# A change to a kernel

A Trainium2 kernel in Tile for eight cores. Each change is traced through the code before it is run; then its result is given, and at the end why.

## The inputs

From the reference program:

~~~python
kernel_name = 'mk_recurrent_d1_jaxref_r8_442af5'
~~~

The reference program's inputs, by name, type and shape, before any split over the cores:

~~~text
L0_attn_x: bfloat16 [2, 1024, 512]
L0_attn_Wq: bfloat16 [512, 512]
L0_attn_Wkv: bfloat16 [512, 256]
L0_attn_Wo: bfloat16 [512, 512]
L0_attn_bo: bfloat16 [512]
L0_ffn_gate_w: bfloat16 [1376, 512]
L0_ffn_up_w: bfloat16 [1376, 512]
L0_ffn_down_w: bfloat16 [512, 1376]
L0_ffn_gate_a: bfloat16 [16, 512]
L0_ffn_gate_b: bfloat16 [1376, 16]
L0_ffn_up_a: bfloat16 [16, 512]
L0_ffn_up_b: bfloat16 [1376, 16]
L0_ffn_down_a: bfloat16 [16, 1376]
L0_ffn_down_b: bfloat16 [512, 16]
~~~

## The kernel

This version passes the check below.

~~~python
from contextlib import ExitStack
import concourse.bass as bass
import concourse.tile as tile
from concourse import mybir
BF = mybir.dt.bfloat16
F16 = mybir.dt.float16
F32 = mybir.dt.float32
ALU = mybir.AluOpType
ACTF = mybir.ActivationFunctionType
AX = mybir.AxisListType
PSUM = bass.MemoryType.PSUM
D = 512
HID = 1376
SH = HID // 8
RANK = 16
NT = 11
SBW = 2 * 4 * SH + NT * 64
SHIFT = 152.0
EPS = 1e-5
FFN_SLOTS = (2, 3, 4) + tuple(range(6, 18))
GROUPS = [list(range(8))]
def input_shard_spec():
    return {}
def hw(t):
    return 128 if t < 10 else HID - 1280
def kernel(tc: tile.TileContext, ins: dict, outs: list) -> None:
    nc = tc.nc
    ins = {k: v[:] for k, v in ins.items()}
    x = ins["L0_attn_x"]
    out = outs[0][:]
    pid = nc.partition_id()
    c = pid % 4
    b = pid // 4
    with (
        tc.tile_pool(name="const", bufs=1) as cp,
        tc.tile_pool(name="work", bufs=2) as wp,
        tc.tile_pool(name="pp", bufs=8) as pp,
        tc.tile_pool(name="ps_s", bufs=3, space=PSUM) as ps_s,
        tc.tile_pool(name="ps_a", bufs=1, space=PSUM) as ps_a,
        tc.tile_pool(name="ps_m", bufs=1, space=PSUM) as ps_m,
        tc.manual_schedule(),
    ):
        ve, ac, gp, pe = nc.vector, nc.scalar, nc.gpsimd, nc.tensor
        xown = cp.tile([128, 2, 512], BF, name="xown")
        xv = x.rearrange("b (t i f) d -> b f i t d", t=2, i=128, f=4)
        nc.sync.dma_start(out=xown[:, 0, :], in_=xv[bass.ds(b, 1), bass.ds(c, 1), :, 0, :])
        ac.dma_start(out=xown[:, 1, :], in_=xv[bass.ds(b, 1), bass.ds(c, 1), :, 1, :])
        wkv = cp.tile([128, 4, 256], BF, name="wkv")
        nc.sync.dma_start(out=wkv[:], in_=ins["L0_attn_Wkv"].rearrange("(k p) n -> p k n", p=128))
        wq = cp.tile([128, 4, 512], BF, name="wq")
        gub = cp.tile([86, 2, 2, 16], BF, name="gub")
        gua = cp.tile([112, 2, 2, 512], BF, name="gua")
        dwa = cp.tile([80, HID], BF, name="dwa")
        db = cp.tile([64, 16], BF, name="db")
        ones_f = cp.tile([128, 128], F32, name="ones_f")
        zz = cp.tile([128, 512], BF, name="zz")
        ve.memset(ones_f[:], 1.0)
        ve.memset(zz[:], 0.0)
        ident_f = cp.tile([128, 128], F32, name="ident_f")
        rowi = cp.tile([128, 1], F32, name="rowi")
        gp.affine_select(
            out=ident_f[:], in_=ones_f[:], pattern=[[-1, 128]], compare_op=ALU.is_equal,
            fill=0.0, base=0, channel_multiplier=1,
        )
        for g in range(4):
            gp.iota(
                rowi[32 * g : 32 * g + 32, :], pattern=[[0, 1]], base=0, channel_multiplier=1,
                allow_small_or_imprecise_dtypes=True,
            )
        gp.memset(gua[64:96, :, :, :], 0.0)
        wo = cp.tile([128, 4, 512], BF, name="wo")
        bo = cp.tile([1, 512], BF, name="bo")
        def fsl(n):
            return ins[n][bass.ds(pid * SH, SH), :].rearrange("(f p) d -> p f d", p=86)
        nc.sync.dma_start(out=wq[:], in_=ins["L0_attn_Wq"].rearrange("(k p) n -> p k n", p=128))
        for a, n in enumerate(("gate", "up")):
            nc.sync.dma_start(out=gub[:, a, :, :], in_=fsl(f"L0_ffn_{n}_b"))
        for a, n in enumerate(("gate", "up")):
            nc.sync.dma_start(out=gua[0:86, a, :, :], in_=fsl(f"L0_ffn_{n}_w"))
            nc.sync.dma_start(out=gua[96:112, a, :, :], in_=ins[f"L0_ffn_{n}_a"].unsqueeze(1).to_broadcast([16, 2, 512]))
        nc.sync.dma_start(out=db[:], in_=ins["L0_ffn_down_b"][bass.ds(pid * 64, 64), :])
        for f in range(2):
            for r0, r1, src in (
                (0, 64, ins["L0_ffn_down_w"][bass.ds(pid * 64, 64), :]),
                (64, 80, ins["L0_ffn_down_a"]),
            ):
                nc.sync.dma_start(
                    out=dwa[r0:r1, f * 688 : f * 688 + 688].rearrange("p (r s) -> p r s", r=8),
                    in_=src.rearrange("p (r f s) -> f p r s", r=8, f=2)[f],
                )
        id16 = cp.tile([128, 128], F16, name="id16")
        idb = cp.tile([128, 128], BF, name="idb")
        rgu = cp.tile([112, 2, 2, 86], BF, name="rgu")
        rdn = cp.tile([80, 64], BF, name="rdn")
        onec = cp.tile([128, 1], BF, name="onec")
        gsend = cp.tile([128, 2], BF, name="gsend")
        onesb = cp.tile([1, 128], BF, name="onesb")
        epst = cp.tile([128, 1], F32, name="epst")
        mrow = cp.tile([128, 4, 32], F32, name="mrow")
        ve.memset(epst[:], EPS)
        for g in range(4):
            gp.iota(
                mrow[32 * g : 32 * g + 32, :, :], pattern=[[1, 4], [4, 32]], base=-g, channel_multiplier=-4,
                allow_small_or_imprecise_dtypes=True,
            )
        ve.memset(rgu[64:96, :, :, :], 0.0)
        wkvv = wkv[:].rearrange("p k (h g a e) -> p k h g a e", h=2, g=4, a=2)
        wk2 = cp.tile([128, 4, 4, 2, 16], BF, name="wk2")
        wv2 = cp.tile([128, 4, 2, 4, 16], BF, name="wv2")
        wq2 = cp.tile([128, 4, 4, 4, 2, 16], BF, name="wq2")
        wqv = wq[:].rearrange("p k (g h r e) -> p k h r g e", g=4, h=2, r=4)
        vaug = cp.tile([128, 2, 8, 4, 32], F16, name="vaug")
        vz = vaug[:].rearrange("p b j g e -> p (b j g) e")
        gp.memset(vz[:, :, 16:32], 0.0)
        gp.memset(vz[:, :, 16:17], 1.0)
        tab = cp.tile([128, 2, 5], F32, name="tab")
        sel = cp.tile([128, 2, 5], F32, name="sel")
        m4 = cp.tile([128, 4, 32], BF, name="m4")
        mask = cp.tile([128, 32], BF, name="mask")
        selv = cp.tile([128, 64], F16, name="selv")
        own, nown, e16, qb, qm = ([sel[:, h, i : i + 1] for h in range(2)] for i in range(5))
        half = (b, 1 - b)
        xnT = cp.tile([128, 4, 256], F16, name="xnT")
        kT = [[cp.tile([128, 4, 128], F16, name=f"kT{h}{q}") for q in range(2)] for h in range(2)]
        qT = [[cp.tile([128, 4, 128], F16, name=f"qT{h}{t}") for t in range(2)] for h in range(2)]
        stats = cp.tile([128, 2, 6], F32, name="stats")
        mv = cp.tile([128, 2, 2], F32, name="mv")
        sd = cp.tile([128, 2], F32, name="sd")
        rs = cp.tile([128, 2], F32, name="rs")
        kb = cp.tile([128, 2], F32, name="kb")
        kvs = cp.tile([128, 2, 2, 4, 32], F16, name="kvs")
        kraw = [cp.tile([128, 4, 8, 32], F16, name=f"kraw{t}") for t in range(2)]
        vraw = [cp.tile([128, 4, 8, 32], F16, name=f"vraw{t}") for t in range(2)]
        def busy(n, pool=ps_m, tag="m"):
            pz = pool.tile([128, 512], F32, name="pz", tag=tag)
            for _ in range(n):
                pe.matmul(pz[:], zz[:, 0:128], zz[:], start=True, stop=True)
        def place_wq():
            for h in range(2):
                for rep in range(4):
                    ve.tensor_copy(wq2[:, :, rep, :, bass.ds(half[h], 1), :].squeeze(3), wqv[:, :, h, rep])
        send = cp.tile([128, SBW], BF, name="send")
        wgu = cp.tile([128, 8, 2, 8, 86], BF, name="wgu")
        wdn = cp.tile([128, 8, NT, 64], BF, name="wdn")
        wguf = wgu[:].rearrange("p a f r s -> p a (f r s)")
        def prep_bt():
            pb = ps_s.tile([128, 4, 86], F32, name="mb", tag="S")
            for a in range(2):
                for f in range(2):
                    pe.matmul(
                        pb[96:112, 2 * a + f, :], gub[:, a, f, :], idb[0:86, 0:86], start=True, stop=True,
                        tile_position=(0, 96),
                    )
            ac.copy(rgu[96:112].rearrange("p a f s -> p (a f) s"), pb[96:112])
        def prep_bd():
            pb = ps_s.tile([128, 64], F32, name="mbd", tag="S")
            pe.matmul(pb[64:80], db[:], idb[0:64, 0:64], start=True, stop=True, tile_position=(0, 64))
            ac.copy(rdn[64:80], pb[64:80])
        def prep_gu(f):
            pw = ps_s.tile([128, 8, 128], F32, name="mw", tag="S")
            for a in range(2):
                for k in range(4):
                    pe.matmul(
                        pw[:, 4 * a + k, 0:86], gua[:, a, f, k * 128 : k * 128 + 128], rgu[:, a, f, :],
                        start=True, stop=True,
                    )
            ac.copy(
                send[:, 4 * SH * f : 4 * SH * (f + 1)].rearrange("p (a s) -> p a s", a=8), pw[:, :, 0:86]
            )
        def prep_dn():
            pd = ps_s.tile([128, 16, 64], F32, name="md", tag="S")
            for t in range(NT):
                m = hw(t)
                pe.matmul(pd[0:m, t, :], dwa[:, 128 * t : 128 * t + m], rdn[:], start=True, stop=True)
            ve.tensor_scalar(
                send[:, 8 * SH : SBW - 64], pd[:, 0:10].rearrange("p t d -> p (t d)"), 0.5, None, op0=ALU.mult
            )
            ve.tensor_scalar(send[0:96, SBW - 64 : SBW], pd[0:96, 10, :], 0.5, None, op0=ALU.mult)
        warm = cp.tile([128, 1], F32, name="warm")
        ve.tensor_copy(id16[:], ident_f[:])
        ve.tensor_copy(idb[:], ident_f[:])
        ve.tensor_copy(selv[:], id16[:, bass.ds(b * 64, 64)])
        ve.tensor_copy(rdn[0:64], idb[0:64, 0:64])
        ve.memset(send[96:128, SBW - 64 : SBW], 0.0)
        ve.tensor_scalar(tab[:, 0, 0:1], rowi[:], 16.0, None, op0=ALU.is_lt)
        ve.tensor_scalar(tab[:, 1, 0:1], rowi[:], 16.0, None, op0=ALU.is_ge)
        ve.tensor_scalar(tab[:, 0, 2:3], rowi[:], 16.0, None, op0=ALU.is_equal)
        ve.tensor_scalar(tab[:, 1, 2:3], rowi[:], 0.0, None, op0=ALU.is_equal)
        ve.tensor_scalar(tab[:, :, 1:2], tab[:, :, 0:1], -0.5, None, op0=ALU.mult)
        ve.tensor_scalar(tab[:, :, 3:4], tab[:, :, 2:3], -SHIFT, None, op0=ALU.mult)
        ve.tensor_scalar(tab[:, :, 4:5], tab[:, :, 2:3], -1.0, 1.0, op0=ALU.mult, op1=ALU.add)
        busy(8)
        def ln(t):
            ve.bn_stats(stats[:, t, :], xown[:, t, :])
            ve.bn_aggr(mv[:, t, :], stats[:, t, :])
            ac.activation(sd[:, t : t + 1], mv[:, t, 1:2], ACTF.Sqrt, bias=epst[:])
            if t == 0:
                for h in range(2):
                    ve.tensor_copy(sel[:, h : h + 1, :], tab[:, bass.ds(half[h], 1), :])
            ve.reciprocal(rs[:, t : t + 1], sd[:, t : t + 1])
            xn = wp.tile([128, 512], F16, name="xn")
            ve.tensor_scalar(
                xn[:], xown[:, t, :], mv[:, t, 0:1], rs[:, t : t + 1], op0=ALU.subtract, op1=ALU.mult
            )
            pt = ps_s.tile([128, 4, 128], F16, name="mt", tag="S")
            for k in range(4):
                pe.transpose(pt[:, k, :], xn[:, k * 128 : k * 128 + 128], id16[:])
            return pt
        def kv_mm(t, a):
            w = (wk2, wv2)[a]
            p_ = ps_s.tile([128, 128], F32, name="mk", tag="S")
            for k in range(4):
                pe.matmul(
                    p_[:], w[:, k].rearrange("p a b e -> p (a b e)"), xnT[:, k, 128 * t : 128 * t + 128],
                    start=k == 0, stop=k == 3,
                )
            (ac.copy if t else ve.tensor_copy)(kvs[:, a, t].rearrange("p j s -> p (j s)"), p_[:])
        pt0 = ln(0)
        pt1 = ln(1)
        ac.activation(warm[:], sd[:, 1:2], ACTF.Exp, scale=-1.0)
        for h in range(2):
            ve.tensor_copy(wk2[:, :, :, bass.ds(half[h], 1), :].squeeze(3), wkvv[:, :, h, :, 0, :])
        ve.tensor_copy(xnT[:, :, 0:128], pt0[:])
        for h in range(2):
            ve.tensor_copy(wv2[:, :, h, :, :], wkvv[:, :, h, :, 1, :])
        kv_mm(0, 0)
        kv_mm(0, 1)
        ve.tensor_copy(rgu[0:86].rearrange("p a f s -> p (a f) s"), idb[0:86, 0:86].unsqueeze(1).to_broadcast([86, 4, 86]))
        place_wq()
        ve.tensor_copy(xnT[:, :, 128:256], pt1[:])
        ve.tensor_scalar(m4[:], mrow[:], 0.0, None, op0=ALU.is_ge)
        ve.tensor_copy(mask[:].unsqueeze(1), m4[:, bass.ds(c, 1), :])
        ve.memset(onesb[:], 1.0)
        ve.memset(onec[:], 1.0)
        ve.memset(gsend[:], 0.0)
        qraw = cp.tile([128, 4, 128], F16, name="qraw")
        pqs = []
        def q_mm(t):
            if t == 0:
                pq = ps_a.tile([128, 4, 128], F32, name="mq0", tag="O")
            else:
                pq = ps_m.tile([128, 4, 128], F32, name="mq", tag="m")
            for rep in range(4):
                for k in range(4):
                    pe.matmul(
                        pq[:, rep, :], wq2[:, k, rep].rearrange("p g z e -> p (g z e)"),
                        xnT[:, k, 128 * t : 128 * t + 128], start=k == 0, stop=k == 3,
                    )
            if t == 0:
                ac.activation(qT[0][t][:], pq[:], ACTF.Identity, bias=qb[0], scale=qm[0])
                pqs.append(pq)
            else:
                ve.tensor_copy(qraw[:], pq[:])
        stack = ExitStack()
        landing = [kraw[0][:], vraw[0][:], wgu[:], kraw[1][:], vraw[1][:], wdn[:]]
        cc = stack.enter_context(tc.collective(replica_groups=GROUPS, shared_outs=landing, sems=7))
        def cast(n, dst, src, pattern):
            inc = cc.remote_dma_broadcast_einops(dst, src, remote_sem=cc.sems[n], repeat=pattern)
            return lambda: cc.wait_inc(cc.sems[n], inc, acquire=[dst])
        def cast_kv(t):
            return [cast(2 * t + a, (kraw, vraw)[a][t][:], kvs[:, a, t], "R p j s -> S p j R s") for a in range(2)]
        def cast_gu(f):
            return cast(
                4 + f, wgu[:, :, f], send[:, 4 * SH * f : 4 * SH * (f + 1)].rearrange("p (a s) -> p a s", a=8),
                "R p a s -> S p a R s",
            )
        def cast_dn():
            return cast(
                6, wdn[:], send[:, 8 * SH :].rearrange("p (t d) -> p t d", d=64), "R p t d -> S p R t d"
            )
        lands = cast_kv(0)
        q_mm(0)
        prep_bt()
        prep_gu(0)
        lands.append(cast_gu(0))
        kv_mm(1, 0)
        kv_mm(1, 1)
        prep_bd()
        prep_gu(1)
        lands += cast_kv(1)
        lands.append(cast_gu(1))
        def k_recv(h, q):
            eng = gp if q or h else ve
            if q == 0:
                ve.tensor_scalar(
                    kb[:, h : h + 1], kraw[0][:, 0, 4 * h, 0:1], nown[h], e16[h], op0=ALU.mult, op1=ALU.add
                )
            eng.tensor_scalar(
                kT[h][q][:].rearrange("p j (c s) -> p j c s", c=4),
                kraw[q][:, :, 4 * h : 4 * h + 4, :], own[h], kb[:, h : h + 1], op0=ALU.mult, op1=ALU.add,
            )
        def v_recv(q):
            pv = ps_m.tile([128, 2, 4, 64], F32, name="mvv", tag="m")
            for h in range(2):
                for jj in range(4):
                    pe.matmul(
                        pv[:, h, jj, :], vraw[q][:, jj, 4 * h : 4 * h + 4, :].rearrange("p c s -> p (c s)"),
                        selv[:], start=True, stop=True,
                    )
            for h in range(2):
                ve.tensor_copy(
                    vaug[:, h, 4 * q : 4 * q + 4, :, 0:16], pv[:, h].rearrange("p j (g e) -> p j g e", g=4)
                )
        def load_rest():
            gp.memset(wo[:, :, 0:1], 0.0)
            gp.memset(bo[:, 0:1], 0.0)
            for gl in range(2):
                for h in range(2):
                    nc.sync.dma_start(
                        out=wo[64 * gl : 64 * gl + 64, 2 * h : 2 * h + 2, :],
                        in_=ins["L0_attn_Wo"].rearrange("(gp gl h p) d -> gl h p gp d", gp=2, gl=2, h=2, p=64)[gl, h],
                    )
            nc.sync.dma_start(out=bo[:], in_=ins["L0_attn_bo"].unsqueeze(0))
        pending, late = [], []
        hid = cp.tile([128, NT + 1, 256], BF, name="hid")
        g2 = cp.tile([128, 2, 512], F32, name="g2")
        good = cp.tile([128, 4, 4, 4], F32, name="good")
        gsum = cp.tile([128, 2], F32, name="gsum")
        gall = cp.tile([128, 8, 2], BF, name="gall")
        goodn = cp.tile([1, 1], mybir.dt.int32, name="goodn")
        ctxT = [cp.tile([128, 4, 128], BF, name=f"ctx{t}") for t in range(2)]
        def ffn_up(tt):
            ts = slice(128 * tt, 128 * tt + 128)
            for u0 in range(0, NT, 2):
                nu = min(2, NT - u0)
                m = hw(u0)
                pg = ps_m.tile([128, 2, 2, 128], F32, name="mg", tag="m")
                for a in (1, 0):
                    for u in range(nu):
                        for k in range(4):
                            o = 128 * (u0 + u)
                            pe.matmul(
                                pg[0:m, a, u, :], wguf[:, 4 * a + k, o : o + m], xnT[:, k, ts],
                                start=k == 0, stop=k == 3,
                            )
                    if a == 1:
                        yield
                sb = wp.tile([128, 2, 2, 128], F32, name="sb")
                ve.tensor_copy(sb[0:m, :, 0:nu], pg[0:m, :, 0:nu])
                def post(u0=u0, nu=nu, m=m, sb=sb):
                    th = wp.tile([128, 2, 128], F32, name="th")
                    ac.activation(th[0:m, 0:nu], sb[0:m, 0, 0:nu], ACTF.Tanh, scale=0.5)
                    gu = wp.tile([128, 2, 128], F32, name="gu")
                    gp.tensor_tensor(gu[0:m, 0:nu], sb[0:m, 0, 0:nu], sb[0:m, 1, 0:nu], op=ALU.mult)
                    late.append(lambda: ve.scalar_tensor_tensor(
                        hid[0:m, u0 : u0 + nu, ts], th[0:m, 0:nu], 1.0, gu[0:m, 0:nu], op0=ALU.add, op1=ALU.mult
                    ))
                pending.append(post)
                yield
        def ffn_down(t):
            pf = ps_m.tile([128, 512], F32, name="mf", tag="m")
            for u in range(NT):
                m = hw(u)
                pe.matmul(
                    pf[:].rearrange("p (r d) -> p r d", r=8),
                    hid[0:m, u, t * 128 : t * 128 + 128],
                    wdn[0:m, :, u, :],
                    start=u == 0, stop=u == NT - 1,
                )
                if u % 2 and u < 10:
                    yield
            sb = wp.tile([128, 512], F32, name="sb2")
            (ac.copy if t else ve.tensor_copy)(sb[:], pf[:])
            def post():
                th = wp.tile([128, 512], F32, name="th2")
                ac.activation(th[:], sb[:], ACTF.Tanh, scale=0.5)
                late.append(lambda: ve.scalar_tensor_tensor(
                    g2[:, t, :], th[:], 1.0, sb[:], op0=ALU.add, op1=ALU.mult
                ))
            pending.append(post)
            yield
        every = [[cp.tile([128, 8, 256], BF, name=f"every{t}{q}") for q in range(2)] for t in range(2)]
        def wo_mm(t, us, first, last):
            if first:
                pos[t] = (ps_s if t else ps_m).tile([128, 512], F32, name="mo", tag="S" if t else "m")
                pe.matmul(pos[t][:], onesb[:], bo[:], start=True, stop=False)
            for u in us:
                pe.matmul(pos[t][:], ctxT[t][:, u, :], wo[:, u, :], start=False, stop=last and u == us[-1])
        pos = {}
        def finish(t, again=False):
            y = wp.tile([128, 512], F32, name="y")
            yo = wp.tile([128, 512], BF, name="yo")
            last = t == 1 and not again
            outs_ = [e[:] for e in every[t]] + ([gall[:]] if last else [])
            with tc.collective(replica_groups=GROUPS, shared_outs=outs_, sems=len(outs_)) as cc:
                incs = []
                if last:
                    ve.tensor_scalar(good[:], good[:], 0.0, None, op0=ALU.is_equal)
                    ve.tensor_reduce(gsum[:, 0:1], good[:].rearrange("p a b c -> p (a b c)"), axis=AX.X, op=ALU.add)
                    ve.tensor_copy(gsend[:, 0:1], gsum[:, 0:1])
                    ginc = cc.remote_dma_broadcast_einops(
                        gall[:], gsend[:], remote_sem=cc.sems[2], repeat="R p f -> S p R f"
                    )
                if not last:
                    ve.scalar_tensor_tensor(y[:], pos[t][:], 0.5, g2[:, t], op0=ALU.mult, op1=ALU.mult)
                for q in range(2):
                    qs = slice(256 * q, 256 * q + 256)
                    if last:
                        ve.scalar_tensor_tensor(y[:, qs], pos[t][:, qs], 0.5, g2[:, t, qs], op0=ALU.mult, op1=ALU.mult)
                    ve.tensor_tensor(yo[:, qs], y[:, qs], xown[:, t, qs], op=ALU.add)
                    incs.append(cc.remote_dma_broadcast_einops(
                        every[t][q][:], yo[:, qs], remote_sem=cc.sems[q], repeat="R p f -> S p R f"
                    ))
                for q in range(2):
                    cc.wait_inc(cc.sems[q], incs[q], acquire=[every[t][q][:]])
                if last:
                    cc.wait_inc(cc.sems[2], ginc, acquire=[gall[:]])
            for q in range(2):
                qs = slice(256 * q, 256 * q + 256)
                for bb in range(2):
                    (nc.sync if bb == 0 or t == 0 else nc.scalar).dma_start(
                        out=out[bb].rearrange("(t i c) d -> t i c d", t=2, i=128, c=4)[t][:, :, qs],
                        in_=every[t][q][:, 4 * bb : 4 * bb + 4, :],
                    )
        def sets_of(t):
            d = 4 * t
            out = []
            for h in range(2):
                out += [[(h, d, 0, 0)], [(h, d + 1, 32, 0), (h, d + 3, 96, 384)]]
                if h == 0:
                    out.append([(0, d + 2, 64, 0), (1, d + 2, 64, 256)])
                out += [[(h, j, 0, 0)] for j in range(d)]
            return out
        sets = [(t, ps) for t in range(2) for ps in sets_of(t)]
        left = {(t, h): 4 + 4 * t for t in range(2) for h in range(2)}
        Os = {}
        def scores(st):
            t, ps = st
            S = [ps_s.tile([128, 2, 512], F32, name="S", tag="S") for _ in range(2)]
            for h, j, i0, c0 in ps:
                n = 128 - i0
                for g in range(4):
                    pe.matmul(
                        S[g // 2][:, g % 2, c0 : c0 + 4 * n].rearrange("p (r n) -> p r n", r=4),
                        kT[h][j // 4][32 * g : 32 * g + 32, j % 4, :],
                        qT[h][t][32 * g : 32 * g + 32, :, i0:128],
                        start=True, stop=True,
                    )
            return S
        def expo(st, S):
            P = pp.tile([128, 2, 512], BF, name="P")
            ac.activation(P[:], S[:], ACTF.Exp, scale=0.25)
            return P
        def masks(st, P, eng2):
            t, ps = st
            for u, (h, j, i0, c0) in enumerate(ps):
                n = 128 - i0
                if j >= 4 * t:
                    dv = P[:, :, c0 : c0 + 4 * n].rearrange("p g (r n) -> p g r n", r=4)[:, :, :, 0:32]
                    (eng2 if u else ve).tensor_tensor(
                        dv, dv, mask[:].unsqueeze(1).unsqueeze(1).to_broadcast([128, 2, 4, 32]), op=ALU.mult
                    )
        def pv(t, part, Ps):
            h, j, i0, c0 = part
            full = 4 + 4 * t
            if left[t, h] == full:
                Os[t, h] = ps_a.tile([128, 4, 128], F32, name="O", tag="O")
            O, n = Os[t, h], 128 - i0
            for g in range(4):
                pe.matmul(
                    O[32 * g : 32 * g + 32, :, i0:128], vaug[:, h, j, g, :],
                    Ps[g // 2][:, g % 2, c0 : c0 + 4 * n].rearrange("p (r n) -> p r n", r=4),
                    start=left[t, h] == full, stop=left[t, h] == 1, tile_position=(0, 32 * g),
                )
            left[t, h] -= 1
            return left[t, h] == 0
        def norm_copy(t, h):
            osb = wp.tile([128, 4, 128], BF, name="osb")
            if (t, h) == (1, 1):
                ac.copy(osb[:, 0:2], Os[t, h][:, 0:2])
                ve.tensor_copy(osb[:, 2:4], Os[t, h][:, 2:4])
            else:
                ve.tensor_copy(osb[:], Os[t, h][:])
            return t, h, osb
        def norm_div(nm):
            t, h, osb = nm
            tp = ps_a.tile([128, 6, 128], BF, name="tp", tag="O")
            pt, pc = tp[:, 0:4], tp[:, 4:6]
            for r in range(4):
                pe.transpose(pt[:, r, :], osb[:, r, :], idb[:])
            R = wp.tile([128, 4, 4], F32, name="R")
            ptv = pt.rearrange("p r (g e) -> p r g e", g=4)
            L = wp.tile([128, 4, 4], F32, name="L")
            ve.tensor_scalar(L[:], ptv[:, :, :, 16], 2.0**-104, None, op0=ALU.max)
            ve.reciprocal(R[:], L[:])
            cq = wp.tile([128, 4, 4, 16], BF, name="cq")
            ve.tensor_tensor(
                cq[:].rearrange("p g r e -> p r g e"), ptv[:, :, :, 0:16],
                R[:].unsqueeze(3).to_broadcast([128, 4, 4, 16]), op=ALU.mult,
            )
            W = wp.tile([128, 4, 4], F32, name="W")
            gp.tensor_scalar(W[:], R[:], 2.0**-120, 2.0**102, op0=ALU.max, op1=ALU.min)
            gp.tensor_tensor(good[:, 2 * t + h], W[:], R[:], op=ALU.subtract)
            return t, h, cq, pc
        def norm_ctx(nm):
            t, h, cq, pc = nm
            for u in range(2):
                pe.transpose(pc[:, u, :], cq[:, 2 * u : 2 * u + 2].rearrange("p g r e -> p (g r e)"), idb[:])
            ve.tensor_copy(ctxT[t][:, 2 * h : 2 * h + 2, :], pc)
        def fill1():
            yield from ffn_up(0)
            yield from ffn_down(0)
            up1 = ffn_up(1)
            yield next(up1)
            yield next(up1)
            wo_mm(0, range(1), True, False)
            yield
            wo_mm(0, range(1, 4), False, True)
            finish(0)
            yield
            yield from up1
            yield from ffn_down(1)
        def exact():
            pos4 = cp.tile([128, 4], F32, name="pos4")
            cown = cp.tile([128, 1], F32, name="cown")
            later = cp.tile([128, 4, 4, 32], F32, name="later")
            gp.iota(pos4[:], pattern=[[1, 4]], base=0, channel_multiplier=0, allow_small_or_imprecise_dtypes=True)
            ve.tensor_copy(cown[:], pos4[:, bass.ds(c, 1)])
            gp.iota(
                later[:], pattern=[[128, 4], [1, 4], [4, 32]], base=0, channel_multiplier=-4,
                allow_small_or_imprecise_dtypes=True,
            )
            ve.tensor_scalar(later[:], later[:], cown[:], -1e30, op0=ALU.is_gt, op1=ALU.mult)
            lat = later[:].rearrange("p j f i -> p (j f i)")
            for t in range(2):
                w = 512 * (t + 1)
                for h in range(2):
                    cq = wp.tile([128, 4, 4, 16], BF, name="cq")
                    for g in range(4):
                        for r in range(4):
                            S = ps_s.tile([128, 1024], F32, name="Sx", tag="S")
                            for q in range(t + 1):
                                pe.matmul(
                                    S[:, 512 * q : 512 * q + 512], qT[h][t][32 * g : 32 * g + 32, r, :],
                                    kT[h][q][32 * g : 32 * g + 32].rearrange("p j n -> p (j n)"),
                                    start=True, stop=True,
                                )
                            ss = wp.tile([128, 1024], F32, name="ss")
                            if t:
                                ve.tensor_copy(ss[:, 0:512], S[:, 0:512])
                            ve.tensor_tensor(ss[:, w - 512 : w], S[:, w - 512 : w], lat, op=ALU.add)
                            mx = wp.tile([128, 2], F32, name="mx")
                            ve.tensor_reduce(mx[:, 0:1], ss[:, 0:w], axis=AX.X, op=ALU.max)
                            ve.tensor_scalar(mx[:, 1:2], mx[:, 0:1], -0.25, None, op0=ALU.mult)
                            px = wp.tile([128, 1024], BF, name="px")
                            ls = wp.tile([128, 2], F32, name="ls")
                            ac.activation(
                                px[:, 0:w], ss[:, 0:w], ACTF.Exp, bias=mx[:, 1:2], scale=0.25, accum_out=ls[:, 0:1]
                            )
                            ve.reciprocal(ls[:, 1:2], ls[:, 0:1])
                            tx = ps_s.tile([128, 8, 128], BF, name="tx", tag="S")
                            for j in range(w // 128):
                                pe.transpose(tx[:, j, :], px[:, 128 * j : 128 * j + 128], idb[:])
                            pxT = wp.tile([128, 8, 128], BF, name="pxT")
                            ve.tensor_copy(pxT[:, 0 : w // 128], tx[:, 0 : w // 128])
                            ox = ps_a.tile([128, 16], F32, name="ox", tag="O")
                            for j in range(w // 128):
                                pe.matmul(
                                    ox[:], pxT[:, j, :], vaug[:, h, j, g, 0:16], start=j == 0, stop=j == w // 128 - 1
                                )
                            ve.tensor_scalar(cq[:, g, r, :], ox[:], ls[:, 1:2], None, op0=ALU.mult)
                    pcx = ps_a.tile([128, 2, 128], BF, name="pcx", tag="O")
                    for u in range(2):
                        pe.transpose(pcx[:, u, :], cq[:, 2 * u : 2 * u + 2].rearrange("p g r e -> p (g r e)"), idb[:])
                    ve.tensor_copy(ctxT[t][:, 2 * h : 2 * h + 2, :], pcx[:])
                wo_mm(t, range(4), True, True)
                finish(t, again=True)
        prep_dn()
        lands.append(cast_dn())
        for land in lands:
            land()
        stack.close()
        k_recv(0, 0)
        k_recv(1, 0)
        f1 = fill1()
        def flush(q):
            for f in q:
                f()
            q.clear()
        def between(n):
            if n == 0:
                q_mm(1)
                k_recv(0, 1)
                k_recv(1, 1)
                for h in range(2):
                    gp.tensor_scalar(qT[h][1][:], qraw[:], qm[h], qb[h], op0=ALU.mult, op1=ALU.add)
            elif n == 1:
                v_recv(0)
                busy(1, ps_a, "O")
            elif n == 3:
                load_rest()
            elif n == 5:
                v_recv(1)
        todo, old, nm, stage = [], None, None, 0
        other = []
        def do_pv():
            nonlocal nm, stage
            while todo:
                t, part, Ps = todo.pop(0)
                if pv(t, part, Ps):
                    nm, stage = norm_copy(t, part[0]), 1
                    break
        for n, st in enumerate(sets):
            S = scores(st)
            P0 = expo(st, S[0])
            if n == 0:
                ve.tensor_scalar(qT[1][0][:], pqs[0][:], qm[1], qb[1], op0=ALU.mult, op1=ALU.add)
            if stage == 3:
                norm_ctx(nm)
            if old is not None:
                for P in old[1]:
                    masks(old[0], P, gp if n > 3 else ve)
            flush(pending)
            P1 = expo(st, S[1])
            if n == 2:
                do_pv()
            between(n)
            if n in FFN_SLOTS:
                next(f1, None)
            if stage == 3:
                stage = 0
                do_pv()
            elif stage == 2:
                nm = norm_div(nm)
            if n in FFN_SLOTS:
                next(f1, None)
            if old is not None:
                (t, ps), Ps = old
                for part in ps:
                    (other if part[0] != ps[0][0] else todo).append((t, part, Ps))
                if ps[0][:2] == (1, 4 * t):
                    todo.extend(other)
                    other.clear()
                if stage != 2 and n != 1:
                    do_pv()
            flush(late)
            stage += stage > 0
            old = (st, (P0, P1))
        flush(pending)
        flush(late)
        todo.append((1, old[0][1][0], old[1]))
        do_pv()
        next(f1, None)
        next(f1, None)
        nm = norm_div(nm)
        for _ in f1:
            flush(pending)
            flush(late)
        flush(pending)
        wo_mm(1, range(2), True, False)
        norm_ctx(nm)
        flush(late)
        wo_mm(1, range(2, 4), False, True)
        finish(1)
        pgc = ps_a.tile([1, 16], F32, name="gc", tag="O")
        pe.matmul(pgc[:], onec[:], gall[:].rearrange("p r f -> p (r f)"), start=True, stop=True)
        ve.tensor_reduce(gsum[0:1, 1:2], pgc[:], axis=AX.X, op=ALU.add)
        ve.tensor_copy(goodn[:], gsum[0:1, 1:2])
        total = nc.values_load(goodn[:], min_val=0, max_val=8 * 128 * 64)
        with tc.If(total < 8 * 128 * 64):
            exact()
~~~

## The check

Each version is built for the chip and then run in the instruction-level simulator with its race detector on. The run must end, and the outputs must be finite and agree with the reference within bounds. A version can fail by a data race, a semaphore race, a deadlock, NaN or inf, wrong values, a read of memory that it has not written, or a refusal by the build. The simulator fills memory that was never written with NaN and refuses most reads of bytes that still belong to an earlier tile. Tile gives a tile its slot at its first write; tiles of one tag take their slots in the order in which the code first writes them, while other ready work may be reordered; a deadlock over slots is found when the kernel is built.

## Change 1, to the kernel above

~~~diff
--- before.py
+++ after.py
@@ -78,16 +78,6 @@
         for a, n in enumerate(("gate", "up")):
             nc.sync.dma_start(out=gua[0:86, a, :, :], in_=fsl(f"L0_ffn_{n}_w"))
             nc.sync.dma_start(out=gua[96:112, a, :, :], in_=ins[f"L0_ffn_{n}_a"].unsqueeze(1).to_broadcast([16, 2, 512]))
-        nc.sync.dma_start(out=db[:], in_=ins["L0_ffn_down_b"][bass.ds(pid * 64, 64), :])
-        for f in range(2):
-            for r0, r1, src in (
-                (0, 64, ins["L0_ffn_down_w"][bass.ds(pid * 64, 64), :]),
-                (64, 80, ins["L0_ffn_down_a"]),
-            ):
-                nc.sync.dma_start(
-                    out=dwa[r0:r1, f * 688 : f * 688 + 688].rearrange("p (r s) -> p r s", r=8),
-                    in_=src.rearrange("p (r f s) -> f p r s", r=8, f=2)[f],
-                )
         id16 = cp.tile([128, 128], F16, name="id16")
         idb = cp.tile([128, 128], BF, name="idb")
         rgu = cp.tile([112, 2, 2, 86], BF, name="rgu")
@@ -176,6 +166,19 @@
                 send[:, 8 * SH : SBW - 64], pd[:, 0:10].rearrange("p t d -> p (t d)"), 0.5, None, op0=ALU.mult
             )
             ve.tensor_scalar(send[0:96, SBW - 64 : SBW], pd[0:96, 10, :], 0.5, None, op0=ALU.mult)
+        def load_down():
+            gp.memset(dwa[:, 0:1], 0.0)
+            gp.memset(dwa[:, 688:689], 0.0)
+            nc.sync.dma_start(out=db[:], in_=ins["L0_ffn_down_b"][bass.ds(pid * 64, 64), :])
+            for f in range(2):
+                for r0, r1, src in (
+                    (0, 64, ins["L0_ffn_down_w"][bass.ds(pid * 64, 64), :]),
+                    (64, 80, ins["L0_ffn_down_a"]),
+                ):
+                    nc.sync.dma_start(
+                        out=dwa[r0:r1, f * 688 : f * 688 + 688].rearrange("p (r s) -> p r s", r=8),
+                        in_=src.rearrange("p (r f s) -> f p r s", r=8, f=2)[f],
+                    )
         warm = cp.tile([128, 1], F32, name="warm")
         ve.tensor_copy(id16[:], ident_f[:])
         ve.tensor_copy(idb[:], ident_f[:])
@@ -190,13 +193,11 @@
         ve.tensor_scalar(tab[:, :, 3:4], tab[:, :, 2:3], -SHIFT, None, op0=ALU.mult)
         ve.tensor_scalar(tab[:, :, 4:5], tab[:, :, 2:3], -1.0, 1.0, op0=ALU.mult, op1=ALU.add)
         busy(8)
-        def ln(t):
+        def stat(t):
             ve.bn_stats(stats[:, t, :], xown[:, t, :])
             ve.bn_aggr(mv[:, t, :], stats[:, t, :])
             ac.activation(sd[:, t : t + 1], mv[:, t, 1:2], ACTF.Sqrt, bias=epst[:])
-            if t == 0:
-                for h in range(2):
-                    ve.tensor_copy(sel[:, h : h + 1, :], tab[:, bass.ds(half[h], 1), :])
+        def normed(t):
             ve.reciprocal(rs[:, t : t + 1], sd[:, t : t + 1])
             xn = wp.tile([128, 512], F16, name="xn")
             ve.tensor_scalar(
@@ -206,6 +207,7 @@
             for k in range(4):
                 pe.transpose(pt[:, k, :], xn[:, k * 128 : k * 128 + 128], id16[:])
             return pt
+        pkv = {}
         def kv_mm(t, a):
             w = (wk2, wv2)[a]
             p_ = ps_s.tile([128, 128], F32, name="mk", tag="S")
@@ -214,19 +216,28 @@
                     p_[:], w[:, k].rearrange("p a b e -> p (a b e)"), xnT[:, k, 128 * t : 128 * t + 128],
                     start=k == 0, stop=k == 3,
                 )
-            (ac.copy if t else ve.tensor_copy)(kvs[:, a, t].rearrange("p j s -> p (j s)"), p_[:])
-        pt0 = ln(0)
-        pt1 = ln(1)
-        ac.activation(warm[:], sd[:, 1:2], ACTF.Exp, scale=-1.0)
+            pkv[t, a] = p_
+        def kv_evac(t, a):
+            (ac.copy if t or a else ve.tensor_copy)(kvs[:, a, t].rearrange("p j s -> p (j s)"), pkv[t, a][:])
+        stat(0)
+        for h in range(2):
+            ve.tensor_copy(sel[:, h : h + 1, :], tab[:, bass.ds(half[h], 1), :])
+        pt0 = normed(0)
         for h in range(2):
             ve.tensor_copy(wk2[:, :, :, bass.ds(half[h], 1), :].squeeze(3), wkvv[:, :, h, :, 0, :])
         ve.tensor_copy(xnT[:, :, 0:128], pt0[:])
+        kv_mm(0, 0)
+        stat(1)
+        ac.activation(warm[:], sd[:, 1:2], ACTF.Exp, scale=-1.0)
+        ve.tensor_copy(rgu[0:86].rearrange("p a f s -> p (a f) s"), idb[0:86, 0:86].unsqueeze(1).to_broadcast([86, 4, 86]))
         for h in range(2):
             ve.tensor_copy(wv2[:, :, h, :, :], wkvv[:, :, h, :, 1, :])
-        kv_mm(0, 0)
+        kv_evac(0, 0)
         kv_mm(0, 1)
-        ve.tensor_copy(rgu[0:86].rearrange("p a f s -> p (a f) s"), idb[0:86, 0:86].unsqueeze(1).to_broadcast([86, 4, 86]))
+        prep_bt()
         place_wq()
+        kv_evac(0, 1)
+        pt1 = normed(1)
         ve.tensor_copy(xnT[:, :, 128:256], pt1[:])
         ve.tensor_scalar(m4[:], mrow[:], 0.0, None, op0=ALU.is_ge)
         ve.tensor_copy(mask[:].unsqueeze(1), m4[:, bass.ds(c, 1), :])
@@ -269,12 +280,13 @@
                 6, wdn[:], send[:, 8 * SH :].rearrange("p (t d) -> p t d", d=64), "R p t d -> S p R t d"
             )
         lands = cast_kv(0)
+        load_down()
         q_mm(0)
-        prep_bt()
         prep_gu(0)
         lands.append(cast_gu(0))
-        kv_mm(1, 0)
-        kv_mm(1, 1)
+        for a in range(2):
+            kv_mm(1, a)
+            kv_evac(1, a)
         prep_bd()
         prep_gu(1)
         lands += cast_kv(1)
@@ -565,12 +577,12 @@
                     ve.tensor_copy(ctxT[t][:, 2 * h : 2 * h + 2, :], pcx[:])
                 wo_mm(t, range(4), True, True)
                 finish(t, again=True)
-        prep_dn()
-        lands.append(cast_dn())
         for land in lands:
             land()
+        k_recv(0, 0)
+        prep_dn()
+        cast_dn()()
         stack.close()
-        k_recv(0, 0)
         k_recv(1, 0)
         f1 = fill1()
         def flush(q):
~~~

### Trace

1. The hunks, in order.
   - H1 removes from the early `nc.sync` run the load of `db` and the four loads of `dwa`.
   - H2 adds `load_down()`: two one-column `gp.memset`s of `dwa`, then the same five DMAs.
   - H3 splits `ln` into `stat` (`stats`, `mv`, `sd`) and `normed` (`rs`, `xn`, PSUM `mt`, tag S). The `sel` copy leaves the function.
   - H4 adds `pkv`, and H5 first splits `kv_mm` into matmuls (`mk`, tag S) and `kv_evac` (to `kvs`). The (0,1) evacuation moves from Vector to Scalar.
   - H5 reorders the start: `kv_mm(0, 0)` precedes `stat(1)`, `prep_bt()` comes before `place_wq()`, and `normed(1)` comes after `kv_evac(0, 1)`.
   - H6 calls `load_down()` after `cast_kv(0)`, drops the old `prep_bt()`, and pairs `kv_mm(1, a)` with `kv_evac(1, a)`.
   - H7 puts the landing waits and `k_recv(0, 0)` ahead of `prep_dn()` and `cast_dn()()`, all before `stack.close()`.

2. H1 and H2: are `db` and `dwa` still written before their first reads? `db` is read by `prep_bd()` and `dwa` by `prep_dn()`. Program order is `load_down()`, `q_mm(0)`, `prep_gu(0)`, `kv_mm(1, ·)`, `prep_bd()`, and much later `prep_dn()`. Both readers follow the writers in the trace, so each gets a read-after-write dependency on the DMA semaphore. Nothing between the old and new place reads either tile.

3. Coverage of `dwa` [80, 1376]: f=0 writes columns 0..687 and f=1 writes 688..1375, each on rows 0..63 and 64..79. The r=8 view gives 8 × 86 = 688 columns. All 80 rows and 1376 columns are written, so `dwa[:, 1280:1376]` at t=10, m=96, is covered.

4. Could the memsets land on top of the loaded data? `gp.memset(dwa[:, 0:1], 0.0)` overlaps both f=0 DMAs in column 0, and `dwa[:, 688:689]` overlaps both f=1 DMAs in their first column. The memsets are traced first, so every DMA carries a write-after-write wait on the Pool memset. The operand is 80 partitions of bf16 in SBUF starting at partition 0, with byte offsets 0 and 1376, both even. The Trainium skill's SBUF page only asks for a start at a multiple of the element size. The order is closed by the tile dependency.

5. H2 inside the collective: the sync queue issues DMAs with a `pid` offset while remote casts may be in flight. `db` and `dwa` are not in `landing`, and no peer writes them. None of these loads transposes in the crossbar; they are plain strided copies, so the DMA page's transpose hazard beside remote writes is not met. The semaphores of plain DMAs come from Tile and not from `cc.sems`.

6. H3: `stat(0)` writes `mv[:,0]` and `sd[:,0]`; `normed(0)` reads `sd[:, 0:1]` and `mv`. `stat(1)` precedes `normed(1)` by several lines. `sel` is copied from `tab` after all five `tab` columns are written, and before its first readers, `qb[0]` and `qm[0]` in `q_mm(0)`. `warm` reads `sd[:, 1:2]` directly after `stat(1)` writes it. Same-engine reads behind writes in Vector (for instance `mv` after `bn_aggr`) need a semaphore by the Trainium skill's VectorE page, and Tile emits it. No read precedes its write.

7. H4/H5 slots: tag S in `ps_s` has 3 slots, each 4 KiB from `pw` and `S`. First writes in the new order:
   - `mt` for t=0 takes slot 0, `mk` (0,0) slot 1, `mk` (0,1) slot 2.
   - `mb` needs slot 0 again. Its last reader is `ve.tensor_copy(xnT[:, :, 0:128], pt0[:])`, traced earlier.
   - `mt` for t=1 needs slot 1. Its reader is `kv_evac(0, 0)`, traced before `kv_mm(0, 1)`.
   - `mw` for f=0 needs slot 0 once more. Its reader is the `rgu` copy in `prep_bt`, before `normed(1)`.
   - `mk` (1,0) and `mk` (1,1) need the other two slots, freed by `kv_evac(0, 1)` and by the copy of `pt1` into `xnT`.
   - `mbd` needs slot 0, freed by the `send` copy; `mw` f=1 needs the slot of `mk` (1,0), freed by `kv_evac(1, 0)`.
   - `md` needs slot 1, freed by `kv_evac(1, 1)`; the first `S` pair takes the following slots, freed by the `rdn` and `send` copies.
   Each releasing read is traced before the write that wants the slot, so allocation cannot form a cycle.

8. Engine queues against that order. Scalar runs Sqrt 0, Sqrt 1, Exp `warm`, the copy from `mb`, then the evacuation (0,1). Tensor runs transposes 0, `mk` (0,0), `mk` (0,1), `mb`, transposes 1. Vector runs `xnT` half 0, `stat(1)`, `rgu`, `wv2`, evacuation (0,0), `place_wq`, then `normed(1)`. `mk` (0,1) needs `wv2`, which is earlier on Vector. Transposes 1 need `xn` from Vector, which needs Sqrt 1. Every cross wait points backwards, so no queue waits on its own future.

9. Does the earlier `prep_bt()` have its inputs? `gub` is still loaded in the early sync run, and `idb` is written before `busy(8)`. Its output is `rgu[96:112]`. Rows 0..85 come from the moved Vector copy, and rows 64..95 were zeroed by the earlier `ve.memset(rgu[64:96...])`; the copy follows and keeps 86..95 zero. `prep_gu(0)` reads all 112 rows afterwards. The contents equal the earlier version's.

10. Is PSUM held too long in the split evacuation? `pkv[t, a]` keeps the handle and `kv_evac` reads that same tile. Between `kv_mm(0, 0)` and `kv_evac(0, 0)` no new tag-S tile is written. Between `kv_mm(0, 1)` and its evacuation only `mb` is, in slot 0. Neither bank is overwritten early. Scalar reading PSUM into fp16 SBUF is legal; only Scalar's PSUM writes need 4-byte dtypes.

11. H6: `cast_kv(0)` reads `kvs[:, 0, 0]` and `kvs[:, 1, 0]`, both evacuated earlier. `cast_kv(1)` comes after the loop that evacuates (1,0) and (1,1). `xnT[:, :, 128:256]` is written before `kv_mm(1, ·)`. All sources are ready in trace order.

12. H7: does a cross-core cycle arise now that `cast_dn` is sent after waits? The six waits are on `cc.sems[0]`..`[5]`. Each core sends all six of those casts before its first wait: `cast_kv(0)`, `cast_gu(0)`, `cast_kv(1)`, `cast_gu(1)`. None of them depends on a landing. So every core passes the six waits, then sends on `cc.sems[6]`, and then waits on 6. All eight cores reach that send, so there is no hang.

13. Could an increment be met by the wrong wait? `cast_dn` alone uses `remote_sem=cc.sems[6]`, and `sems=7` covers index 6. `cast_dn()()` calls the returned lambda, so sem 6 is waited on before `stack.close()`. A fast peer's increment reaches only sem 6. A core leaves only after all its arrivals, so none is outstanding at its exit.

14. Does `k_recv(0, 0)` read `kraw[0]` too early? It reads inside the open collective. The wait for `kraw[0]` ran with `acquire=[dst]` in `for land in lands: land()`, so the read of `kraw[0][:, 0, 0, 0:1]` and of `[:, :, 0:4, :]` follows an acquired landing. No later cast targets `kraw`; the only cast still to come writes `wdn`. Whether the collective's close restricts such a read is not printed; the acquire is the printed hand-over of the bytes.

15. `prep_dn()` after it: `rdn[0:64]` comes from `idb` and `rdn[64:80]` from `prep_bd()`. `dwa` is loaded by step 3. It writes `send[:, 8*SH:]`, with rows 96..127 of the last 64 columns zeroed earlier. Earlier casts read only `send[:, 0:8*SH]`, disjoint from it. `wdn` is first read in `ffn_down`, after the wait.

16. Weighing: no slot, semaphore or content fault was found. The riskiest new access is the read of `kraw[0]` by `k_recv(0, 0)` before `stack.close()`; `cc.wait_inc(cc.sems[n], inc, acquire=[dst])` closes it. The remaining doubt is unprinted builder rules for work inside an open collective. The forecast is a pass.

Verdict before the run: it passes the check (chance of passing: 79 in 100).

### Result

The version passed the check.

## Why change 1 passed

A near version failed with a data race:

~~~text
concourse.bass_interp.WorkerRaceCondition: Worker process crashed during simulation: 1 (exit code 1), 2 (exit code 1), 4 (exit code 1), 5 (exit code 1), 6 (exit code 1), 8 (exit code 1)
Worker 1 raised bass_rust.RaceCondition: Multi-core race on kraw0_193: prior op issued by core 0, current op issued by core 0 (detected on core 0)
READ(kraw0_193) without proper synchronization with prior op WRITE(kraw0_193) that updates collective_0_88 to 2, but this READ only waited on collective_0_88 >= 0.
[cut]
~~~

From that version to this one:

~~~diff
--- before.py
+++ after.py
@@ -578,9 +578,9 @@
                 wo_mm(t, range(4), True, True)
                 finish(t, again=True)
+        for land in lands:
+            land()
         k_recv(0, 0)
         prep_dn()
-        lands.append(cast_dn())
-        for land in lands:
-            land()
+        cast_dn()()
         stack.close()
         k_recv(1, 0)
~~~

The riskiest place is `k_recv(0, 0)`, moved inside the open collective. Its Vector operations read `kraw[0]`, which all eight cores fill by remote broadcast; the write in the message is core 0's own. The rule, from the tools' settled facts: `cc.wait_inc`, as called here, executes nothing. It declares a count, and this core's later accesses to the `acquire=` buffers wait for it. What keeps the read right is therefore its place after `for land in lands: land()`, since `cast` gives each wait `acquire=[dst]`.

The near version traced `k_recv(0, 0)` before that loop. Nothing had been declared for `kraw[0]`, so the message says the READ "only waited on collective_0_88 >= 0" after a WRITE that updates it to 2. The 2 agrees with one push adding 2 to the receiver's semaphore. The semaphore is likely `cc.sems[0]`, and the reader likely the first `tensor_scalar` of `k_recv(0, 0)`, the one writing `kb`. In the starting kernel the loop and `stack.close()` both came before `k_recv(0, 0)`.

Sending `cast_dn` after the six declarations closes no cycle, because they hold no engine. In the order of the code `k_recv(0, 0)` does hold Vector until `kraw[0]` has landed, ahead of the writes of `send` in `prep_dn()`, but the casts that fill `kraw[0]` depend on no landing. Its own `cast_dn()()` declares `wdn` before `ffn_down` reads it. The moved `dwa` and `db` loads come before `prep_dn()` and `prep_bd()` in program order, so Tile orders those reads.

On a chip. No chip run of this version is shown, and a pass in the simulator leaves that open.

The trace in hindsight. The forecast was right. Step 14 decided it by asking what hands `kraw[0]` over and naming `acquire=[dst]`.

Step 12 is false in "every core passes the six waits, then sends": the declarations execute nothing and do not hold the send. Of the six landings only that of `kraw[0]` stands in its way, through `k_recv(0, 0)` ahead of `prep_dn()` on Vector. Step 13 is false in "sem 6 is waited on before `stack.close()`": sem 6's count is only declared there, and later accesses to `wdn` wait. Step 14 is false in "The wait for `kraw[0]` ran": it did not run; `k_recv`'s read carries it. The conclusions of all three survive.

Step 13's "A core leaves only after all its arrivals" rested on no printed line, but it holds: at the end of a Tile kernel every announced count is waited for, and all seven are announced here. The pass settles, for the simulator, step 14's doubt about reading inside an open collective. Step 7 is right that allocation forms no cycle.

To carry over. When a read of a broadcast landing buffer is moved earlier, check that the `cc.wait_inc` naming that buffer in `acquire=` is called before it in program order. A landing loop placed after the read protects nothing.
